# A change to a kernel

A Trainium2 kernel in raw Bass for eight cores. Each change is traced through the code before it is run; then its result is given, and at the end why.

## The inputs

From the reference program:

~~~python
kernel_name = 'mk_prb_d1_jaxref_1024_d5c7aa'
def setup_inputs(seed: int = 0):
    np.random.seed(seed)
    _w = jnp.asarray
    def _L0_attn_setup():
        import jax, jax.numpy as jnp
        import numpy as np
        B, S, D_IN, D_OUT, H = (4, 2048, 1024, 1024, 16)
        HD = D_OUT // H
        key = jax.random.key(seed)
        ks = jax.random.split(key, 6)
        s = 1.0 / np.sqrt(D_IN)
        return {'x': jax.random.normal(ks[0], (B, S, D_IN), dtype=jnp.float32), 'Wq': jax.random.uniform(ks[1], (D_IN, D_OUT), jnp.float32, -s, s), 'Wk': jax.random.uniform(ks[2], (D_IN, D_OUT), jnp.float32, -s, s), 'Wv': jax.random.uniform(ks[3], (D_IN, D_OUT), jnp.float32, -s, s), 'Wo': jax.random.uniform(ks[4], (D_OUT, D_OUT), jnp.float32, -s, s), 'bo': jax.random.uniform(ks[5], (D_OUT,), jnp.float32, -s, s)}
    _L0_attn_in = _L0_attn_setup()
    def _L0_ffn_setup():
        import jax, jax.numpy as jnp
        import numpy as np
        H = 1024
        I = 512
        E = 8
        K = 2
        SI = I * 2
        B, S = (2, 1024)
        def _mlp(x, gw, uw, dw):
            return jax.nn.silu(x @ gw.T) * (x @ uw.T) @ dw.T
        key = jax.random.key(seed)
        ks = jax.random.split(key, 9)
        s = 0.02
        return {'x': jax.random.normal(ks[0], (B, S, H), jnp.float32), 'gate_w': jax.random.normal(ks[1], (E, H), jnp.float32) * s, 'lb_bias': jnp.zeros((E,), jnp.float32), 'expert_gate_w': jax.random.normal(ks[2], (E, I, H), jnp.float32) * s, 'expert_up_w': jax.random.normal(ks[3], (E, I, H), jnp.float32) * s, 'expert_down_w': jax.random.normal(ks[4], (E, H, I), jnp.float32) * s, 'shared_gate_w': jax.random.normal(ks[5], (SI, H), jnp.float32) * s, 'shared_up_w': jax.random.normal(ks[6], (SI, H), jnp.float32) * s, 'shared_down_w': jax.random.normal(ks[7], (H, SI), jnp.float32) * s}
    _L0_ffn_in = _L0_ffn_setup()
    _d = {
        "L0_attn_x": _L0_attn_in["x"],
        "L0_attn_Wq": _L0_attn_in["Wq"],
        "L0_attn_Wk": _L0_attn_in["Wk"],
        "L0_attn_Wv": _L0_attn_in["Wv"],
        "L0_attn_Wo": _L0_attn_in["Wo"],
        "L0_attn_bo": _L0_attn_in["bo"],
        "L0_ffn_gate_w": _L0_ffn_in["gate_w"],
        "L0_ffn_lb_bias": _L0_ffn_in["lb_bias"],
        "L0_ffn_expert_gate_w": _L0_ffn_in["expert_gate_w"],
        "L0_ffn_expert_up_w": _L0_ffn_in["expert_up_w"],
        "L0_ffn_expert_down_w": _L0_ffn_in["expert_down_w"],
        "L0_ffn_shared_gate_w": _L0_ffn_in["shared_gate_w"],
        "L0_ffn_shared_up_w": _L0_ffn_in["shared_up_w"],
        "L0_ffn_shared_down_w": _L0_ffn_in["shared_down_w"],
    }
    _x0 = _d["L0_attn_x"]
    _d["L0_attn_x"] = jax.random.normal(jax.random.fold_in(jax.random.key(seed), 1), (2, 8192, 1024), dtype=_x0.dtype)
    del _x0
    return _d
~~~

## The kernel

This version passes the check below. Parts that the changes do not touch are left out, as marked.

~~~python
import numpy as np
import concourse.bass as bass
import concourse.bacc as bacc
import concourse.mybir as mybir
from concourse.bass_utils import run_bass_kernel_spmd
from contextlib import ExitStack
F32 = mybir.dt.float32
BF16 = mybir.dt.bfloat16
I32 = mybir.dt.int32
U32 = mybir.dt.uint32
AF = mybir.ActivationFunctionType
ALU = mybir.AluOpType
AX = mybir.AxisListType
D = 1024
NH = 16
HD = 64
NE = 8
IE = 512
EXP_SHIFT = 2.0
LN_EPS = 1e-5
def units_of(g):
    units = [[(kt, 0, 0)] for kt in range(16 * g)]
    units.append([(16 * g, 0, 0)])
    for a in range(1, 8):
        units.append([(16 * g + a, 32 * a, 0), (16 * g + 16 - a, 512 - 32 * a, 512 - 32 * a)])
    units.append([(16 * g + 8, 256, 0)])
    return units
class SelfCount:
    def __init__(self, eng, sem):
        self.eng = eng
        self.sem = sem
        self.n = 0
    def inc(self, ins):
        ins.then_inc(self.sem, 1)
        self.n += 1
    def settle(self):
        self.eng.wait_ge(self.sem, self.n)
def build_nc(S=8192):
    T = S // 4
    PFX = S
    NKT = PFX // 128
    NQT = T // 128
    NQB = T // 512
    NCH = S // 512
    NCHO = T // 512
    NT = 2 * S // 128
    NBLK = (2 * T - NE) // 256 + NE
    WE = 24 * IE
    UNITS = [units_of(g) for g in range(NQB)]
    NU = [len(u) for u in UNITS]
    NUH = sum(NU)
    NGRP = 8 * NQB
    nc = bacc.Bacc("TRN2", target_bir_lowering=False,
                   dynamic_dma_scratch_size=16384)
    x_b = nc.dram_tensor("x_b", [NCH, 128, 8 * 512], F32, kind="ExternalInput")
    x_o = nc.dram_tensor("x_o", [NCH, 128, 8 * 512], F32, kind="ExternalInput")
    x_own = nc.dram_tensor("x_own", [T, D], F32, kind="ExternalInput")
    wq = nc.dram_tensor("wq", [128, 8 * D], F32, kind="ExternalInput")
    wk = nc.dram_tensor("wk", [128, 8 * D], F32, kind="ExternalInput")
    wv = nc.dram_tensor("wv", [128, 8 * D], F32, kind="ExternalInput")
    wo = nc.dram_tensor("wo", [128, 8 * D], F32, kind="ExternalInput")
    bo = nc.dram_tensor("bo", [1, D], F32, kind="ExternalInput")
    gwT = nc.dram_tensor("gwT", [128, 8 * NE], F32, kind="ExternalInput")
    lb = nc.dram_tensor("lb", [1, NE], F32, kind="ExternalInput")
    wexp = nc.dram_tensor("wexp", [NE, 128, WE], F32, kind="ExternalInput")
    sgwT = nc.dram_tensor("sgwT", [128, 8 * 2 * IE], F32, kind="ExternalInput")
    suwT = nc.dram_tensor("suwT", [128, 8 * 2 * IE], F32, kind="ExternalInput")
    sdwT = nc.dram_tensor("sdwT", [128, 8 * D], F32, kind="ExternalInput")
    msk = nc.dram_tensor("msk", [128, 32], F32, kind="ExternalInput")
    y = nc.dram_tensor("y", [T, D], F32, kind="ExternalOutput")
    k_spill = nc.dram_tensor("k_spill", [8, 128, PFX], BF16, kind="Internal")
    v_spill = nc.dram_tensor("v_spill", [8, 128, NKT * 128], BF16, kind="Internal")
    wgu_d = nc.dram_tensor("wgu_d", [NE * 128, 16 * IE], BF16, kind="Internal")
    wdn_d = nc.dram_tensor("wdn_d", [NE * 128, 8 * IE], BF16, kind="Internal")
    xs = nc.dram_tensor("xs", [NBLK * 256, D], BF16, kind="Internal")
    ys = nc.dram_tensor("ys", [NBLK * 256, D], F32, kind="Internal")
    xsT_d = nc.dram_tensor("xsT_d", [NBLK, 128, 8 * 256], BF16, kind="Internal")
    r_spill = nc.dram_tensor("r_spill", [T, D], F32, kind="Internal")
    es = ExitStack()
    def sb(st, name, shape, dtype):
        return st.enter_context(nc.sbuf_tensor(name, shape, dtype))
    def ps(st, name, shape, dtype=F32):
        return st.enter_context(nc.psum_tensor(name, shape, dtype))
    def sem(name):
        return es.enter_context(nc.semaphore(name))
    ones_mat = sb(es, "ones_mat", [128, 128], BF16)
    ones_col_f = sb(es, "ones_col_f", [128, 1], F32)
    ones_row_f = sb(es, "ones_row_f", [1, 128], F32)
    ones_blk = sb(es, "ones_blk", [128, 32], BF16)
    sel_f = sb(es, "sel_f", [128, 128], F32)
    msk_sb = sb(es, "msk_sb", [128, 32], BF16)
    ones_row_bf = sb(es, "ones_row_bf", [1, 128], BF16)
    eps_col = sb(es, "eps_col", [128, 1], F32)
    lb_sb = sb(es, "lb_sb", [1, NE], F32)
    m1o = sb(es, "m1o", [128, NQT * NE], BF16)
    m2o = sb(es, "m2o", [128, NQT * NE], BF16)
    rs_o = sb(es, "rs_o", [128, NQT], F32)
    nm_o = sb(es, "nm_o", [128, NQT], F32)
    idx1 = sb(es, "idx1", [128, NQT], U32)
    idx2 = sb(es, "idx2", [128, NQT], U32)
    widx = sb(es, "widx", [128, NBLK], U32)
    coef1 = sb(es, "coef1", [128, NQT], F32)
    coef2 = sb(es, "coef2", [128, NQT], F32)
    ctmp = sb(es, "ctmp", [128, NQT * NE], F32)
    sc_row = sb(es, "sc_row", [1, 16], F32)
    wmean_row = sb(es, "wmean_row", [1, NE], F32)
    xn_own = sb(es, "xn_own", [128, 8 * T], BF16)
    QW = 8 * T + 8 * D
# ... lines 109 to 147 left out
        same = sb(m, "same", [128, NBLK], F32)
        mmo = sb(m, "mmo", [128, NQT * NE], BF16)
        nb8 = sb(m, "nb8", [128, NE], F32)
        cum8 = sb(m, "cum8", [128, NE], F32)
        off8 = sb(m, "off8", [128, NE], F32)
        tnm = sb(m, "tnm", [128, NT], F32)
        tvar = sb(m, "tvar", [128, NT], F32)
        trs = sb(m, "trs", [128, NT], F32)
        tr1 = sb(m, "tr1", [128, NT], F32)
        tr2 = sb(m, "tr2", [128, NT], F32)
        wsum = sb(m, "wsum", [128, 16], F32)
        lgt = xc[0]
        sgt = xc[1]
        m1t = x2[0][:, 0:NT * NE]
        m2t = x2[1][:, 0:NT * NE]
        pos = nm_sb[:, 0:NQT * NE]
        tot = nm_sb[:, NQT * NE:2 * NQT * NE]
        pk = nm_sb[:, 2 * NQT * NE:2 * NQT * NE + 2 * NQT]
        rs_t = nm_sb[:, 288:288 + 4 * NQT]
        nm_t = nm_sb[:, 288 + 4 * NQT:288 + 8 * NQT]
        base = rs_sb[:, 0:(NQT + 1) * NE]
        psSt = ps(m, "psSt", [128, 512])
        psM1 = ps(m, "psM1", [128, 512])
        psM2 = ps(m, "psM2", [128, 512])
        psTt = ps(m, "psTt", [128, 512])
        psK = [ps(m, f"psK{i}", [128, 512]) for i in range(2)]
        psV = [ps(m, f"psV{i}", [128, 512]) for i in range(2)]
    cw = sb(es, "cw", [128, 8 * T + 8 * D], BF16)
    ctxT = cw[:, 0:8 * T]
    wo_sb = cw[:, 8 * T:8 * T + 8 * D]
    with ExitStack() as m:
        l_sb = sb(m, "l_sb", [128, 512], F32)
        rl_sb = sb(m, "rl_sb", [128, 512], F32)
        xf = [sb(m, f"xf{i}", [128, D], F32) for i in range(2)]
        kring, vring = [], []
        for i in range(2):
            kring.append(sb(m, f"kring{i}", [128, PFX], BF16))
            vring.append(sb(m, f"vring{i}", [128, PFX], BF16))
        xt = [wq_sb[:, (5 + i) * 1024:(6 + i) * 1024] for i in range(3)]
        xst = wq_sb[:, 5 * 1024:7 * 1024]
        pt = [wq_sb[:, i * 1024:(i + 1) * 1024] for i in range(5)]
        psO = [ps(m, f"psO{i}", [128, 512]) for i in range(2)]
        psL = [ps(m, f"psL{i}", [128, 512]) for i in range(2)]
        psS = [ps(m, f"psS{i}", [128, 1024]) for i in range(2)]
    with ExitStack() as m:
        wgu = [qw[:, i * 16 * IE:(i + 1) * 16 * IE] for i in range(2)]
        wdn = [qw[:, (32 + 8 * i) * IE:(40 + 8 * i) * IE] for i in range(2)]
        sgw = cw[:, 0:8 * 2 * IE]
        suw = cw[:, 8 * 2 * IE:16 * 2 * IE]
        sdw = cw[:, 16 * 2 * IE:16 * 2 * IE + 8 * D]
        xr = [sb(m, f"xr{i}", [128, D], F32) for i in range(3)]
        xsT = [sb(m, f"xsT{i}", [128, 8 * 256], BF16) for i in range(2)]
        sg_buf = [sb(m, f"sg{i}", [128, 512], BF16) for i in range(2)]
        h_sb = [sb(m, f"h{i}", [128, 4 * 256], BF16) for i in range(2)]
        ysb = [sb(m, f"ysb{i}", [128, D], F32) for i in range(4)]
        hs_sb = [sb(m, f"hs{i}", [128, 8 * 512], BF16) for i in range(2)]
        gat = [sb(m, f"gat{i}", [128, D], F32) for i in range(4)]
        bo_sb = sb(m, "bo_sb", [1, D], BF16)
        xr = xr + gat
        psGx = [ps(m, f"psGx{i}", [128, 512]) for i in range(2)]
        psUx = [ps(m, f"psUx{i}", [128, 512]) for i in range(2)]
        psD = [ps(m, f"psD{i}", [128, 512]) for i in range(2)]
        psY = psD
        psWM = ps(m, "psWM", [128, NE])
    s_const = sem("s_const")
    s_sel = sem("s_sel")
    s_gw = sem("s_gw")
    s_smallw = sem("s_smallw")
    s_cs = sem("s_cs")
    s_csb = sem("s_csb")
    s_x0 = [sem(f"s_x0{i}") for i in range(2)]
    s_xb = [sem(f"s_xb{i}") for i in range(2)]
    s_xr = [sem(f"s_xr{i}") for i in range(2)]
    s_sq = sem("s_sq")
    s_strip = sem("s_strip")
    s_st = sem("s_st")
    s_bc = sem("s_bc")
    s_tt = sem("s_tt")
    s_ttc = sem("s_ttc")
    s_var = sem("s_var")
    s_std = sem("s_std")
    s_nrm = sem("s_nrm")
    s_xn = sem("s_xn")
    s_own = sem("s_own")
    s_wk = sem("s_wk")
    s_wv = sem("s_wv")
    s_wq = sem("s_wq")
    s_kmm = sem("s_kmm")
    s_kev = sem("s_kev")
    s_kst = [sem(f"s_kst{i}") for i in range(2)]
    s_vmm = sem("s_vmm")
    s_vev = sem("s_vev")
    s_vst = [sem(f"s_vst{i}") for i in range(2)]
    s_rvar = sem("s_rvar")
    s_rstd = sem("s_rstd")
    s_lg = sem("s_lg")
    s_sig = sem("s_sig")
    s_rt = sem("s_rt")
    s_ws = sem("s_ws")
    s_sc = sem("s_sc")
    s_wmean = sem("s_wmean")
    s_mm = sem("s_mm")
    s_disp = sem("s_disp")
    s_mmo = sem("s_mmo")
    s_cum = sem("s_cum")
    s_cumc = sem("s_cumc")
    s_idx = sem("s_idx")
    s_xf = [sem(f"s_xf{i}") for i in range(2)]
    s_xt = sem("s_xt")
    s_scat = [sem(f"s_scat{i}") for i in range(3)]
    s_zero = sem("s_zero")
    s_xst = sem("s_xst")
    s_xsd = sem("s_xsd")
    s_wbf = sem("s_wbf")
    s_ring = [sem(f"s_ring{i}") for i in range(2)]
    s_smm = sem("s_smm")
    s_exp = sem("s_exp")
    s_msk = sem("s_msk")
    s_pav = sem("s_pav")
    s_grp = sem("s_grp")
    s_lc = sem("s_lc")
    s_lb = sem("s_lb")
    s_rl = sem("s_rl")
    s_ctx = sem("s_ctx")
    s_xl = [sem(f"s_xl{i}") for i in range(7)]
    s_xst3 = [sem(f"s_xst3{i}") for i in range(7)]
    s_wo = sem("s_wo")
    s_bo = sem("s_bo")
    s_o = sem("s_o")
    s_r = sem("s_r")
    s_wmb = sem("s_wmb")
    s_coef = sem("s_coef")
    s_wgu = [sem(f"s_wgu{i}") for i in range(2)]
    s_wdn = [sem(f"s_wdn{i}") for i in range(2)]
    s_xsT = [sem(f"s_xsT{i}") for i in range(2)]
    s_gu = sem("s_gu")
    s_silu = sem("s_silu")
    s_h = sem("s_h")
    s_d = sem("s_d")
    s_ya = sem("s_ya")
    s_yv = sem("s_yv")
    s_yst = [sem(f"s_yst{i}") for i in range(4)]
    s_shw = sem("s_shw")
    s_shd = sem("s_shd")
    s_gat = [sem(f"s_gat{i}") for i in range(2)]
    s_c1 = sem("s_c1")
    s_c2 = sem("s_c2")
    NEV = (NBLK + 1) // 2
    def block_of(b):
        return b // 2 + NEV * (b % 2)
# ... lines 298 to 300 left out
    def beside(b):
        at, of = max(b - 4, 0), NBLK - 4
        return pieces[len(pieces) * at // of:len(pieces) * (at + 1) // of] if b >= 4 else []
    def slot(k):
        return k % 7 if k < NQT else (k - NQT) % 3
    def used(k):
        return sum(1 for i in range(k + 1) if slot(i) == slot(k))
# ... lines 308 to 319 left out
    def at_of(idx):
        ci = idx // 2
        if idx % 2 == 0:
            return max(2 * ci - 1, 0)
        return min(2 * ci + 2, 2 * NCH - 1)
    def own_loads(ci):
        return 16 * (ci // 2 + ci % 2)
    def unit0(q):
        return (q // NQB) * NUH + sum(NU[:q % NQB])
    def masked0(q, u):
        return 9 * q + u - (NU[q % NQB] - 9)
    def pool_program(g):
        def load_x(ci):
            g.dma_start(out=xch[ci % 2][:, :],
                        in_=bass.AP(x_b, ci * 128 * 4096, [[4096, 128], [1, 4096]])
                        ).then_inc(s_xb[ci % 2], 16)
        def load_r(ci):
            g.dma_start(out=xoth[ci % 2],
                        in_=bass.AP(x_o, ci * 128 * 4096, [[4096, 128], [1, 4096]])
                        ).then_inc(s_xr[ci % 2], 16)
        def load_half(dst, src, half, signal):
            g.dma_start(out=dst[:, half * 4096:(half + 1) * 4096],
                        in_=bass.AP(src, half * 4096, [[8 * D, 128], [1, 4096]])
                        ).then_inc(signal, 16)
        g.dma_start(out=gw_sb[:, :], in_=gwT[:, :]).then_inc(s_gw, 16)
# ... lines 345 to 396 left out
            if ci + 2 < NCH:
                g.wait_ge(s_strip, at_of(2 * ci) + 1)
                load_x(ci + 2)
                g.wait_ge(s_strip, at_of(2 * ci + 1) + 1)
                load_r(ci + 2)
            else:
                g.wait_ge(s_strip, at_of(2 * ci + 1) + 1)
                load_half(wq_sb, wq, ci % 2, s_wq)
        g.wait_ge(s_vev, 8 * NCH)
        g.wait_ge(s_idx, 3)
        g.wait_ge(s_kst[0], 16 * NCH)
        g.wait_ge(s_kst[1], 16 * NCH)
        g.wait_ge(s_vst[0], 16 * NCH)
        g.wait_ge(s_vst[1], 16 * NCH)
        load_half(wo_sb, wo, 0, s_wo)
        load_half(wo_sb, wo, 1, s_wo)
        g.wait_ge(s_zero, 16 * (NCH - 1))
        def scatter(tt):
            g.wait_ge(s_xt, tt + 1)
            for idx in (idx1, idx2):
                g.indirect_dma_start(
                    out=xs[:, :], out_offset=bass.IndirectOffsetOnAxis(ap=idx[:, tt:tt + 1], axis=0),
                    in_=xt[tt % 3], in_offset=None).then_inc(s_scat[tt % 3], 16)
        def round_weights(half):
            row = half * 64
            g.dma_start(out=bass.AP(wgu_d, row * 16 * IE, [[16 * IE, 64], [2048, 4], [1, 2048]]),
                        in_=bass.AP(wexp, row * WE, [[WE, 64], [2048, 4], [1, 2048]])
                        ).then_inc(s_wbf, 16)
            g.dma_start(out=bass.AP(wdn_d, row * 8 * IE, [[8 * IE, 64], [2048, 2], [1, 2048]]),
                        in_=bass.AP(wexp, row * WE + 16 * IE, [[WE, 64], [2048, 2], [1, 2048]])
                        ).then_inc(s_wbf, 16)
        for q in range(NGRP):
            for u in range(NU[q % NQB] - 9, NU[q % NQB]):
                n = unit0(q) + u
                at = 8 * T + (n % 5) * 1024
                g.wait_ge(s_exp, n + 1)
                unit = UNITS[q % NQB][u]
                if len(unit) == 1:
                    own = bass.AP(qw, at, [[QW, 128], [512, 2], [1, 32]])
                    by = bass.AP(msk_sb, 0, [[32, 128], [0, 2], [1, 32]])
                else:
                    own = bass.AP(qw, at, [[QW, 128], [512, 2], [unit[1][2], 2], [1, 32]])
                    by = bass.AP(msk_sb, 0, [[32, 128], [0, 2], [0, 2], [1, 32]])
                g.tensor_tensor(own, own, by, ALU.mult).then_inc(s_msk, 1)
            if 2 <= q < NQT + 2:
                scatter(q - 2)
            if q < 2 * NE:
                round_weights(q)
        g.wait_ge(s_pav, 8 * NUH)
        g.wait_ge(s_ctx, NGRP)
        g.dma_start(out=bo_sb[:, :], in_=bo[:, :]).then_inc(s_bo, 16)
        def load_gate_up(b):
            s = block_of(b)
            if b >= 2:
                g.wait_ge(s_gu, gu_at[("r", b - 2, 1)] + 1)
            g.indirect_dma_start(
                out=wgu[b % 2], out_offset=None, in_=wgu_d[:, :],
                in_offset=bass.IndirectOffsetOnAxis(ap=widx[:, s:s + 1], axis=0),
                bounds_check=NE * 128 - 1, oob_is_err=False).then_inc(s_wgu[b % 2], 16)
        def load_down(b):
            s = block_of(b)
            if b >= 2:
                g.wait_ge(s_d, 2 * d_at[("r", b - 2, 1)] + 2)
            g.indirect_dma_start(
                out=wdn[b % 2], out_offset=None, in_=wdn_d[:, :],
                in_offset=bass.IndirectOffsetOnAxis(ap=widx[:, s:s + 1], axis=0),
                bounds_check=NE * 128 - 1, oob_is_err=False).then_inc(s_wdn[b % 2], 16)
        g.wait_ge(s_wbf, 16 * 4 * NE)
        g.wait_ge(s_xsd, 16 * NBLK)
        for b in range(2):
            load_gate_up(b)
            load_down(b)
        g.wait_ge(s_o, 2 * NQT)
        for dst, src in ((sgw, sgwT), (suw, suwT), (sdw, sdwT)):
            g.dma_start(out=dst, in_=src[:, :]).then_inc(s_shw, 16)
        load_gate_up(2)
        for b in range(2, NBLK):
            if b + 1 < NBLK:
                load_gate_up(b + 1)
            load_down(b)
        for i in range(4):
            g.wait_ge(s_yst[i], 16 * len(range(i, 2 * NBLK, 4)))
        for i in range(3, 7):
            g.wait_ge(s_xst3[i], 16 * len(range(i, NQT, 7)))
        for tt in range(NQT):
            if tt >= 2:
                g.wait_ge(s_c1, tt - 1)
                g.wait_ge(s_c2, tt - 1)
            for k, idx in enumerate((idx1, idx2)):
                g.indirect_dma_start(
                    out=gat[2 * (tt % 2) + k][:, :], out_offset=None, in_=ys[:, :],
                    in_offset=bass.IndirectOffsetOnAxis(ap=idx[:, tt:tt + 1], axis=0)
                    ).then_inc(s_gat[tt % 2], 16)
    def pe_program(t):
        def strips(idx):
            ci, other = idx // 2, idx % 2
            n = at_of(idx)
            src = xoth[ci % 2] if other else xch[ci % 2]
            def sums(half):
                for dc in range(4 * half, 4 * half + 4):
                    at = 32 * (dc % 4)
                    t.matmul(psSt[at:at + 32, :], stat_w[:, dc * 32:(dc + 1) * 32],
                             src[:, dc * 512:(dc + 1) * 512], start=(dc < 4), stop=False,
                             tile_position=(0, at), skip_group_check=True)
            def sums_of_squares(half):
                t.wait_ge(s_sq, 2 * n + half + 1)
                for dc in range(4 * half, 4 * half + 4):
                    at = 32 * (dc % 4)
                    ins = t.matmul(psSt[at:at + 32, :], sq_w[:, :],
                                   x2[half][:, (dc % 4) * 512:(dc % 4 + 1) * 512],
                                   start=False, stop=(half == 1),
                                   tile_position=(0, at), skip_group_check=True)
                return ins
            if idx == 0:
# ... lines 511 to 525 left out
        def broadcast(ci):
            t.wait_ge(s_st, at_of(2 * ci) + 1)
            if ci:
                t.wait_ge(s_var, ci)
            t.matmul(psM1[:, :], sel_m[:, :], st_sb[:, :],
                     start=True, stop=True).then_inc(s_bc, 1)
            t.matmul(psM2[:, :], sel_q[:, :], st_sb[:, :],
                     start=True, stop=True).then_inc(s_bc, 1)
        def by_token(idx):
            n = at_of(idx)
            t.wait_ge(s_st, n + 1)
            if n:
                t.wait_ge(s_ttc, n)
            for j in range(4):
                ins = t.matmul(psTt[:, 10 * j:10 * j + 10], st_sb[:, 128 * j:128 * j + 128],
                               sel10[:, :], start=True, stop=True)
            ins.then_inc(s_tt, 1)
        def first_k_blocks():
            for p in range(4):
                t.wait_ge(s_xn, p + 1)
                for hp in range(2):
                    for dc in (2 * p, 2 * p + 1):
                        ins = t.matmul(psK[hp][:, :],
                                       wk_sb[:, dc * D + hp * 128: dc * D + hp * 128 + 128],
                                       xnp[0][:, dc * 512:(dc + 1) * 512],
                                       start=(dc == 0), stop=(dc == 7))
                    if p == 3:
                        ins.then_inc(s_kmm, 1)
        def k_block(ci, hp):
            n = ci * 8 + hp
            if n >= 2:
                t.wait_ge(s_kev, n - 1)
            for dc in range(8):
                ins = t.matmul(psK[n % 2][:, :],
                               wk_sb[:, dc * D + hp * 128: dc * D + hp * 128 + 128],
                               xnp[ci % 2][:, dc * 512:(dc + 1) * 512],
                               start=(dc == 0), stop=(dc == 7))
            ins.then_inc(s_kmm, 1)
        def v_block(ci, j):
            gi, jt = j // 4, j % 4
            n = ci * 8 + j
            if n >= 2:
                t.wait_ge(s_vev, n - 1)
            for dc in range(8):
                ins = t.matmul(psV[n % 2][:, :],
                               xnp[ci % 2][:, dc * 512 + jt * 128: dc * 512 + jt * 128 + 128],
                               wv_sb[:, dc * D + gi * 512: dc * D + gi * 512 + 512],
                               start=(dc == 0), stop=(dc == 7))
            ins.then_inc(s_vmm, 1)
# ... lines 575 to 614 left out
        def dispatch_counts():
            t.wait_ge(s_ws, 2)
            t.matmul(psM2[0:1, 0:16], ones_col_f[:, :], wsum[:, :],
                     start=True, stop=True).then_inc(s_sc, 1)
            t.wait_ge(s_mmo, 1)
            t.matmul(psTt[:, 0:NQT * NE], tri[:, :], mmo[:, :], start=True, stop=True)
            t.matmul(psM1[:, 0:NQT * NE], ones_mat[:, :], mmo[:, :],
                     start=True, stop=True).then_inc(s_cum, 1)
# ... lines 623 to 655 left out
        def context(q, u):
# ... lines 657 to 664 left out
            if u == 0 and q >= 2:
                t.wait_ge(s_ctx, q - 1)
            for kt, q0, c0 in UNITS[g][u]:
                for h in range(2):
# ... lines 669 to 673 left out
        def row_sums(q, u, strip):
            g = q % NQB
            n = unit0(q) + u
            for kt, q0, c0 in UNITS[g][u]:
                for h in range(2):
                    at = 32 * (strip + h)
                    ins = t.matmul(psL[q % 2][at:at + 32, q0:512], ones_blk[:, :],
                                   pt[n % 5][:, h * 512 + c0: h * 512 + c0 + 512 - q0],
                                   start=(u == strip // 2), stop=False, tile_position=(0, at),
                                   skip_group_check=True)
            return ins
        def close(q):
            g = q % NQB
            rows = 64 if g == 0 else 128
            t.wait_ge(s_lc, q + 1)
            t.matmul(psL[q % 2][:, :], sel_f[0:rows, :], l_sb[0:rows, :],
                     start=True, stop=True, skip_group_check=True).then_inc(s_lb, 1)
        order = [(q, u) for q in range(NGRP) for u in range(NU[q % NQB])]
        for n in range(len(order) + 5):
            if n < len(order):
# ... lines 694 to 702 left out
            else:
                for m in (n - 4, n - 3):
                    if 0 <= m < len(order):
                        q, u = order[m]
                        row_sums(q, u, 2 * (u % 2) if q % NQB else 0).then_inc(s_pav, 1)
                        if u == NU[q % NQB] - 1:
                            t.drain().then_inc(s_grp, 1)
                        if q >= 1 and u == 4:
                            close(q - 1)
        close(NGRP - 1)
        t.wait_ge(s_ctx, NGRP)
        t.wait_ge(s_wo, 32)
        for tt in range(NQT):
            for hc in range(2):
# ... lines 717 to 724 left out
                if n == 0:
                    t.wait_ge(s_bo, 16)
                t.matmul(psY[hc][:, :], ones_row_bf[:, :],
                         bo_sb[:, hc * 512: hc * 512 + 512], start=False,
                         stop=True).then_inc(s_o, 1)
        t.wait_ge(s_wmean, 4)
        t.matmul(psWM[:, :], ones_row_f[:, :], wmean_row[:, :],
                 start=True, stop=True).then_inc(s_wmb, 1)
        def gate_up(b):
# ... lines 734 to 736 left out
            for pair in range(2):
                n = gu_at[("r", b, pair)]
                if n >= 2:
                    t.wait_ge(s_silu, n - 1)
                    t.wait_ge(s_h, n - 1)
                for dst, at in ((psGx[n % 2], 0), (psUx[n % 2], 8 * IE)):
                    for half in range(2):
                        ic = 2 * pair + half
                        for dc in range(8):
                            col = at + dc * IE + ic * 128
                            ins = t.matmul(dst[:, half * 256:half * 256 + 256],
                                           wgu[w][:, col:col + 128],
                                           xsT[w][:, dc * 256:(dc + 1) * 256],
                                           start=(dc == 0), stop=(dc == 7))
                ins.then_inc(s_gu, 1)
        def down_free(d, hc):
            if d == 0:
                t.wait_ge(s_r, 2 * NQT)
            elif d_order[d - 1][0] == "r":
                before = sum(1 for item in d_order[:d] if item[0] == "r")
                if hc == 0:
                    t.wait_ge(s_ya, before)
                else:
                    t.wait_ge(s_yv, before)
            else:
                before = sum(1 for item in d_order[:d] if item[0] == "s")
                t.wait_ge(s_shd, 2 * (before - 1) + hc + 1)
# ... lines 764 to 776 left out
        def shared_gate_up(tb, ic):
            n = gu_at[("s", tb, ic)]
            t.wait_ge(s_silu, n - 1)
            t.wait_ge(s_h, n - 1)
            for dst, w in ((psGx[n % 2], sgw), (psUx[n % 2], suw)):
                for dc in range(8):
                    ins = t.matmul(dst[:, :],
                                   w[:, dc * 2 * IE + ic * 128: dc * 2 * IE + ic * 128 + 128],
                                   xn_own[:, dc * T + tb * 512: dc * T + tb * 512 + 512],
                                   start=(dc == 0), stop=(dc == 7))
            ins.then_inc(s_gu, 1)
        def shared_down(tb, j):
            t.wait_ge(s_h, gu_at[("s", tb, 7)] + 1)
            for hc in range(2):
                down_free(d_at[("s", tb, j)], hc)
                for ic in range(8):
                    ins = t.matmul(psD[hc][:, :],
                                   hs_sb[tb % 2][:, ic * 512 + j * 128: ic * 512 + j * 128 + 128],
                                   sdw[:, ic * D + hc * 512: ic * D + hc * 512 + 512],
                                   start=(ic == 0), stop=(ic == 7))
                ins.then_inc(s_d, 1)
        gate_up(0)
        for b in range(NBLK):
            if b + 1 < NBLK:
                gate_up(b + 1)
            for kind, tb, i in beside(b):
                if tb == 0 and kind == "gu":
                    t.wait_ge(s_shw, 48)
                if kind == "gu":
                    shared_gate_up(tb, i)
# ... lines 807 to 815 left out
    def act_program(a):
        def squares(idx, half):
            ci, other = idx // 2, idx % 2
            n = at_of(idx)
            if idx == 0:
                a.wait_ge(s_x0[half], 16)
            elif half == 0:
                if other:
                    a.wait_ge(s_xr[ci % 2], 16 * (ci // 2 + 1))
                else:
                    a.wait_ge(s_xb[ci % 2], own_loads(ci))
                a.wait_ge(s_strip, n)
            src = xoth[ci % 2] if other else xch[ci % 2]
            a.activation(x2[half][:, :], src[:, half * 2048:(half + 1) * 2048],
                         AF.Square).then_inc(s_sq, 1)
        def strip_copy(idx):
            n = at_of(idx)
            a.wait_ge(s_strip, n + 1)
            if n:
                a.wait_ge(s_tt, n)
            a.copy(st_sb[:, :], psSt[:, :]).then_inc(s_st, 1)
        def deviation(ci):
            a.wait_ge(s_var, ci + 1)
            a.activation(var_sb[:, :], var_sb[:, :], AF.Sqrt,
                         bias=eps_col[:, :]).then_inc(s_std, 1)
        def k_copy(ci, hp):
            n = ci * 8 + hp
            a.wait_ge(s_kmm, n + 1)
            if hp % 4 == 0 and ci:
                a.wait_ge(s_kst[hp // 4], 16 * ci)
            a.copy(kev[hp // 4][:, (hp % 4) * 512:(hp % 4) * 512 + 512],
                   psK[n % 2][:, :]).then_inc(s_kev, 1)
        def v_copy(ci, j):
            gi, jt = j // 4, j % 4
            n = ci * 8 + j
            a.wait_ge(s_vmm, n + 1)
            if jt == 0 and ci:
                a.wait_ge(s_vst[gi], 16 * ci)
            a.copy(bass.AP(vev[gi], jt * 128, [[2048, 128], [512, 4], [1, 128]]),
                   bass.AP(psV[n % 2], 0, [[512, 128], [128, 4], [1, 128]])
                   ).then_inc(s_vev, 1)
# ... lines 857 to 898 left out
        for n in range(8 * NCHO):
            hp, tc = n // NCHO, n % NCHO
            a.wait_ge(s_kmm, NCH * 8 + n + 1)
            a.copy(q_sb[:, hp * T + tc * 512: hp * T + tc * 512 + 512],
                   psK[n % 2][:, :]).then_inc(s_kev, 1)
        for q in range(NGRP):
            for u, unit in enumerate(UNITS[q % NQB]):
                n = unit0(q) + u
                wide = 512 - unit[0][1] if len(unit) == 1 else 512
                a.wait_ge(s_smm, n + 1)
                if n >= 5:
                    a.wait_ge(s_pav, n - 4)
                a.activation(bass.AP(qw, 8 * T + (n % 5) * 1024, [[QW, 128], [512, 2], [1, wide]]),
                             bass.AP(psS[n % 2], 0, [[1024, 128], [512, 2], [1, wide]]),
                             AF.Exp, scale=0.125, bias=-EXP_SHIFT).then_inc(s_exp, 1)
        def silu(n):
            gb = n % 2
            a.wait_ge(s_gu, n + 1)
            if n >= 2:
                a.wait_ge(s_h, n - 1)
            a.activation(sg_buf[gb][:, :], psGx[gb][:, :], AF.Silu).then_inc(s_silu, 1)
        def left_half(b, j):
            n = 2 * b + j
            a.wait_ge(s_d, 2 * d_at[("r", b, j)] + 1)
            if n >= 4:
                a.wait_ge(s_yst[n % 4], 16 * (n // 4))
            a.copy(ysb[n % 4][:, 0:512], psD[0][:, :]).then_inc(s_ya, 1)
# ... lines 926 to 938 left out
    def dve_program(v):
# ... lines 940 to 957 left out
        def token_copy(idx):
            v.wait_ge(s_tt, at_of(idx) + 1)
            v.tensor_copy(stt[:, idx * 40:idx * 40 + 40], psTt[:, 0:40]).then_inc(s_ttc, 1)
# ... lines 961 to 994 left out
        def col(k):
            return bass.AP(stt, k, [[NT * 10, 128], [10, NT]])
        def by_expert(tile):
            return bass.AP(tile, 0, [[NT, 128], [1, NT], [0, NE]])
        def grid(tile):
            return tile[:, 0:NT * NE].rearrange("p (t e) -> p t e", e=NE)
        def one_row(tile):
            return bass.AP(tile, 0, [[NE, 128], [0, NT], [1, NE]])
# ... lines 1003 to 1023 left out
        def first_of(mask):
            rt.inc(v.tensor_tensor(grid(lgt), grid(mask), one_row(desc8), ALU.mult))
            rt.settle()
            rt.inc(v.reduce_max(trd[:, :], grid(lgt), axis=AX.X))
            rt.settle()
            rt.inc(v.tensor_tensor(grid(mask), grid(lgt), by_expert(trd), ALU.is_equal))
            rt.settle()
# ... lines 1031 to 1045 left out
        first_of(m2t)
        for stat, dst in ((trs, rs_t), (tnm, nm_t)):
            rt.inc(v.tensor_copy(dst.rearrange("p (j t) -> p j t", j=4),
                                 bass.AP(stat, 0, [[NT, 128], [1, 4], [8, NQT]])))
        rt.settle()
# ... lines 1051 to 1073 left out
        dp.inc(v.tensor_scalar(lt64[:, :], lt64[:, :], 0.0, None, ALU.is_lt))
        v.wait_ge(s_mm, 256)
        v.tensor_tensor(mmo[:, :], m1o[:, :], m2o[:, :], ALU.add).then_inc(s_mmo, 1)
        dp.inc(v.memset(base[:, 0:NE], 0.0))
# ... lines 1078 to 1081 left out
        for tt in range(NQT):
# ... lines 1083 to 1137 left out
        v.tensor_tensor(wmean_row[:, :], sc_row[:, 0:8], sc_row[:, 8:16],
                        ALU.mult).then_inc(s_wmean, 1)
        for q in range(NGRP):
            hp, g = q // NQB, q % NQB
            rows = 64 if g == 0 else 128
            v.wait_ge(s_grp, q + 1)
            if q:
                v.wait_ge(s_lb, q)
            v.tensor_copy(l_sb[0:rows, :], psL[q % 2][0:rows, :]).then_inc(s_lc, 1)
            v.wait_ge(s_lb, q + 1)
            if q:
                v.wait_ge(s_ctx, q)
            v.reciprocal(rl_sb[:, :], psL[q % 2][:, :]).then_inc(s_rl, 1)
            v.wait_ge(s_rl, q + 1)
            v.tensor_tensor(ctxT[:, hp * T + g * 512: hp * T + g * 512 + 512],
                            psO[q % 2][:, :], rl_sb[:, :], ALU.mult).then_inc(s_ctx, 1)
            if 1 <= q <= NQT:
                tt = q - 1
                v.wait_ge(s_xf[tt % 2], 16 * (tt // 2 + 1))
                v.wait_ge(s_mm, 256)
                if tt >= 3:
                    v.wait_ge(s_scat[tt % 3], 32 * (tt // 3))
                v.tensor_scalar(xt[tt % 3], xf[tt % 2][:, :], rs_o[:, tt:tt + 1],
                                nm_o[:, tt:tt + 1], ALU.mult, ALU.add).then_inc(s_xt, 1)
        for n in range(NQT * 2):
            tt, hc = n // 2, n % 2
            if hc == 0:
                v.wait_ge(s_xl[slot(tt)], 16 * used(tt))
            v.wait_ge(s_o, n + 1)
            half = xr[slot(tt)][:, hc * 512:hc * 512 + 512]
            v.tensor_tensor(half, psY[hc][:, :], half, ALU.add).then_inc(s_r, 1)
        v.wait_ge(s_wmb, 1)
        tokens = ctmp.ap().rearrange("p (t e) -> p t e", e=NE)
        for k, (mask, coef) in enumerate(((m1o, coef1), (m2o, coef2))):
# ... lines 1172 to 1177 left out
            v.reduce_sum(coef[:, :], tokens, axis=AX.X).then_inc(s_coef, 1)
        def hidden(n, dst):
            v.wait_ge(s_silu, n + 1)
            v.tensor_tensor(dst, psUx[n % 2][:, :], sg_buf[n % 2][:, :],
                            ALU.mult).then_inc(s_h, 1)
        def expert_hidden(b):
            for pair in range(2):
                if b >= 2 and pair == 0:
                    v.wait_ge(s_d, 2 * d_at[("r", b - 2, 1)] + 2)
                hidden(gu_at[("r", b, pair)], h_sb[b % 2][:, pair * 512:pair * 512 + 512])
        def right_half(b, j):
            n = 2 * b + j
            v.wait_ge(s_d, 2 * d_at[("r", b, j)] + 2)
            if n >= 4:
                v.wait_ge(s_yst[n % 4], 16 * (n // 4))
            v.tensor_copy(ysb[n % 4][:, 512:1024], psD[1][:, :]).then_inc(s_yv, 1)
        def shared_hidden(tb, ic):
            if tb >= 2 and ic == 0:
                v.wait_ge(s_d, 2 * d_at[("s", tb - 2, 3)] + 2)
            hidden(gu_at[("s", tb, ic)], hs_sb[tb % 2][:, ic * 512:(ic + 1) * 512])
        def shared_add(tb, j):
            tt = tb * 4 + j
            k = NQT + tt
            v.wait_ge(s_xl[slot(k)], 16 * used(k))
            for hc in range(2):
                v.wait_ge(s_d, 2 * d_at[("s", tb, j)] + hc + 1)
                half = xr[slot(k)][:, hc * 512:hc * 512 + 512]
                v.tensor_tensor(half, psD[hc][:, :], half, ALU.add).then_inc(s_shd, 1)
# ... lines 1206 to 1216 left out
        HT = NQT // 2
        def choices(tt):
            k = NQT + HT + tt
            v.wait_ge(s_gat[tt % 2], 32 * (tt // 2 + 1))
            v.wait_ge(s_xl[slot(k)], 16 * used(k))
            v.scalar_tensor_tensor(xr[slot(k)][:, :], gat[2 * (tt % 2)][:, :], coef1[:, tt:tt + 1],
                                   xr[slot(k)][:, :], ALU.mult, ALU.add).then_inc(s_c1, 1)
            v.wait_ge(s_c1, tt + 1)
            v.scalar_tensor_tensor(xr[slot(k)][:, :], gat[2 * (tt % 2) + 1][:, :],
                                   coef2[:, tt:tt + 1],
                                   xr[slot(k)][:, :], ALU.mult, ALU.add).then_inc(s_c2, 1)
# ... lines 1228 to 1233 left out
        for tt in range(HT, NQT):
# ... lines 1235 to 1241 left out
    def sp_program(sy):
# ... lines 1243 to 1255 left out
                             ).then_inc(s_kst[half], 16)
            for half in range(2):
                sy.wait_ge(s_vev, 8 * ci + 4 * half + 4)
                sy.dma_start(out=bass.AP(v_spill, half * 4 * 128 * PFX + ci * 512,
                                         [[PFX, 128], [128 * PFX, 4], [1, 512]]),
                             in_=vev[half].ap().rearrange("p (h w) -> p h w", h=4)
                             ).then_inc(s_vst[half], 16)
        sy.wait_ge(s_ws, 1)
        for j in range(4):
            for mask, dst in ((x2[0], m1o), (x2[1], m2o)):
                sy.dma_start(out=dst[32 * j:32 * j + 32, :].rearrange("p (t e) -> p t e", e=NE),
                             in_=bass.AP(mask, j * NE, [[2048, 32], [8 * NE, NQT], [1, NE]])
                             ).then_inc(s_mm, 16)
            for stat, dst in ((rs_t, rs_o), (nm_t, nm_o)):
                sy.dma_start(out=dst[32 * j:32 * j + 32, :],
                             in_=stat[0:32, j * NQT:(j + 1) * NQT]).then_inc(s_mm, 16)
        for half in range(2):
            sy.wait_ge(s_kst[half], 16 * NCH)
            sy.wait_ge(s_vst[half], 16 * NCH)
        sy.wait_ge(s_own, NCH)
        sy.wait_ge(s_ws, 2)
        def load_pair(hp):
            rb = hp % 2
            if hp >= 2:
                sy.wait_ge(s_pav, NUH * (hp - 1))
            sy.dma_start(out=kring[rb][:, :],
                         in_=bass.AP(k_spill, hp * 128 * PFX, [[PFX, 128], [1, PFX]])
                         ).then_inc(s_ring[rb], 16)
            sy.dma_start(out=vring[rb][:, :],
                         in_=bass.AP(v_spill, hp * 128 * PFX, [[PFX, 128], [1, PFX]])
                         ).then_inc(s_ring[rb], 16)
        load_pair(0)
        sy.wait_ge(s_mm, 256)
        for tt in range(2):
            sy.dma_start(out=xf[tt][:, :], in_=x_own[tt * 128:(tt + 1) * 128, :]
                         ).then_inc(s_xf[tt], 16)
        sy.wait_ge(s_sc, 1)
        sy.wait_ge(s_idx, 3)
        sy.wait_ge(s_wmean, 1)
        load_pair(1)
        for tt in range(2, NQT):
            sy.wait_ge(s_xt, tt - 1)
            sy.dma_start(out=xf[tt % 2][:, :], in_=x_own[tt * 128:(tt + 1) * 128, :]
                         ).then_inc(s_xf[tt % 2], 16)
            if tt % NQB == NQB - 1:
                load_pair(tt // NQB + 2)
        for i in range(3):
            sy.wait_ge(s_scat[i], 32 * len(range(i, NQT, 3)))
        for b in range(NBLK):
            if b:
                sy.wait_ge(s_xsd, 16 * b)
            sy.dma_start(out=xst.rearrange("p (c t) -> p c t", c=8),
                         in_=xs[b * 256:(b + 1) * 256, :], transpose=True).then_inc(s_xst, 16)
            sy.wait_ge(s_xst, 16 * (b + 1))
            sy.dma_start(out=bass.AP(xsT_d, b * 128 * 2048, [[2048, 128], [1, 2048]]),
                         in_=xst).then_inc(s_xsd, 16)
            if b == NBLK // 4:
                load_pair(6)
            if b == 5 * NBLK // 8:
                load_pair(7)
        sy.wait_ge(s_pav, 8 * NUH)
        sy.wait_ge(s_ctx, NGRP)
        def tile_from(k):
            i = slot(k)
            if used(k) > 1:
                sy.wait_ge(s_xst3[i], 16 * (used(k) - 1))
            if k < NQT:
                src = x_own[k * 128:(k + 1) * 128, :]
            else:
                if k < NQT + HT:
                    tt, last = k - NQT, k - NQT
                else:
                    tt = k - NQT - HT
                    last = NQT + tt if tt < HT else tt
                sy.wait_ge(s_xst3[slot(last)], 16 * used(last))
                src = r_spill[tt * 128:(tt + 1) * 128, :]
            sy.dma_start(out=xr[i][:, :], in_=src).then_inc(s_xl[i], 16)
        HT = NQT // 2
        for k in range(7):
            tile_from(k)
        sy.wait_ge(s_xsd, 16 * NBLK)
        def load_inputs(b):
            w = b % 2
            if b >= 2:
                sy.wait_ge(s_gu, gu_at[("r", b - 2, 1)] + 1)
            sy.dma_start(out=xsT[w][:, :],
                         in_=bass.AP(xsT_d, block_of(b) * 128 * 2048, [[2048, 128], [1, 2048]])
                         ).then_inc(s_xsT[w], 16)
        load_inputs(0)
        load_inputs(1)
        for tt in range(NQT):
            sy.wait_ge(s_r, 2 * (tt + 1))
            sy.dma_start(out=r_spill[tt * 128:(tt + 1) * 128, :], in_=xr[slot(tt)][:, :]
                         ).then_inc(s_xst3[slot(tt)], 16)
            if tt + 7 < NQT:
                tile_from(tt + 7)
        def store_shared(tt):
            k = NQT + tt
            sy.wait_ge(s_shd, 2 * (tt + 1))
            sy.dma_start(out=r_spill[tt * 128:(tt + 1) * 128, :], in_=xr[slot(k)][:, :]
                         ).then_inc(s_xst3[slot(k)], 16)
            tile_from(k + 3)
        def store_outputs(b):
            for n in (2 * b, 2 * b + 1):
                sy.wait_ge(s_ya, n + 1)
                sy.wait_ge(s_yv, n + 1)
                row = block_of(b) * 256 + (n % 2) * 128
                sy.dma_start(out=ys[row:row + 128, :], in_=ysb[n % 4][:, :]
                             ).then_inc(s_yst[n % 4], 16)
        for b in range(NBLK):
            if b + 2 < NBLK:
                load_inputs(b + 2)
            if b == 4:
                for k in range(NQT, NQT + 3):
                    tile_from(k)
            for kind, tb, i in beside(b):
                if kind == "d":
                    store_shared(tb * 4 + i)
            store_outputs(b)
        for tt in range(NQT):
            k = NQT + HT + tt
            if tt < HT:
                sy.wait_ge(s_c2, tt + 1)
            else:
                sy.wait_ge(s_shd, 2 * (tt + 1))
            sy.dma_start(out=y[tt * 128:(tt + 1) * 128, :], in_=xr[slot(k)][:, :]
                         ).then_inc(s_xst3[slot(k)], 16)
            if tt + 3 < NQT:
                tile_from(k + 3)
        for k in range(2 * NQT + HT - 3, 2 * NQT + HT):
            sy.wait_ge(s_xst3[slot(k)], 16 * used(k))
    with es, nc.Block() as block:
        @block.tensor
        def _(t):
            pe_program(t)
        @block.vector
        def _(v):
            dve_program(v)
        @block.scalar
        def _(s):
            act_program(s)
        @block.gpsimd
        def _(g):
            pool_program(g)
        @block.sync
        def _(sy):
            sp_program(sy)
    nc.compile()
    return nc
def own_rows(p, S):
    return (np.arange(S // 128)[:, None] * 128 + 32 * p + np.arange(32)[None, :]).reshape(-1)
def make_in_maps(inputs):
    x = np.asarray(inputs["L0_attn_x"], np.float32)
    B, S, _ = x.shape
# ... lines 1410 to 1416 left out
    def by_part(w):
        w = np.asarray(w, np.float32)
        return np.ascontiguousarray(w.reshape(8, 128, -1).transpose(1, 0, 2).reshape(128, -1))
    def by_chunk(xt):
        return np.ascontiguousarray(
            xt.reshape(-1, 512, 8, 128).transpose(0, 3, 2, 1).reshape(-1, 128, 8 * 512))
    sgwT = by_part(np.asarray(inputs["L0_ffn_shared_gate_w"]).T)
    suwT = by_part(np.asarray(inputs["L0_ffn_shared_up_w"]).T)
    sdwT = by_part(np.asarray(inputs["L0_ffn_shared_down_w"]).T)
    shared = {
        "wq": by_part(inputs["L0_attn_Wq"]),
        "wk": by_part(inputs["L0_attn_Wk"]),
        "wv": by_part(inputs["L0_attn_Wv"]),
        "wo": by_part(inputs["L0_attn_Wo"]),
        "bo": np.asarray(inputs["L0_attn_bo"], np.float32).reshape(1, D),
        "gwT": by_part(gw.T),
        "lb": np.asarray(inputs["L0_ffn_lb_bias"], np.float32).reshape(1, NE),
        "wexp": wexp, "sgwT": sgwT, "suwT": suwT, "sdwT": sdwT,
    }
    maps = []
    for c in range(8):
# ... lines 1438 to 1441 left out
        m = dict(shared)
        m["x_own"] = np.ascontiguousarray(x[b, own_rows(p, S)])
        m["x_b"] = by_chunk(x[b, order.reshape(-1)])
        m["x_o"] = by_chunk(x[1 - b])
# ... lines 1446 to 1448 left out
def kernel(**inputs):
    x = np.asarray(inputs["L0_attn_x"])
    B, S, _ = x.shape
    nc = build_nc(S)
    in_maps = make_in_maps(inputs)
    res = run_bass_kernel_spmd(nc, in_maps, core_ids=list(range(8)))
    out = np.zeros((2, S, D), np.float32)
    for c in range(8):
        out[c // 4, own_rows(c % 4, S)] = res.results[c]["y"]
    return out
~~~

## The check

Each version is built for the chip and then run in the instruction-level simulator with its race detector on. The run must end, and the outputs must be finite and agree with the reference within bounds. A version can fail by a data race, a semaphore race, a deadlock, NaN or inf, wrong values, a read of memory that it has not written, or a refusal by the build. The simulator fills memory that was never written with NaN and refuses most reads of bytes that still belong to an earlier tile.

## Change 1, to the kernel above

~~~diff
--- before.py
+++ after.py
@@ -72,6 +72,7 @@
     v_spill = nc.dram_tensor("v_spill", [8, 128, NKT * 128], BF16, kind="Internal")
     wgu_d = nc.dram_tensor("wgu_d", [NE * 128, 16 * IE], BF16, kind="Internal")
     wdn_d = nc.dram_tensor("wdn_d", [NE * 128, 8 * IE], BF16, kind="Internal")
+    wsh_d = nc.dram_tensor("wsh_d", [3, 128, 8 * D], BF16, kind="Internal")
     xs = nc.dram_tensor("xs", [NBLK * 256, D], BF16, kind="Internal")
     ys = nc.dram_tensor("ys", [NBLK * 256, D], F32, kind="Internal")
     xsT_d = nc.dram_tensor("xsT_d", [NBLK, 128, 8 * 256], BF16, kind="Internal")
@@ -176,13 +177,13 @@
     ctxT = cw[:, 0:8 * T]
     wo_sb = cw[:, 8 * T:8 * T + 8 * D]
     with ExitStack() as m:
-        l_sb = sb(m, "l_sb", [128, 512], F32)
-        rl_sb = sb(m, "rl_sb", [128, 512], F32)
-        xf = [sb(m, f"xf{i}", [128, D], F32) for i in range(2)]
         kring, vring = [], []
         for i in range(2):
             kring.append(sb(m, f"kring{i}", [128, PFX], BF16))
             vring.append(sb(m, f"vring{i}", [128, PFX], BF16))
+        l_sb = sb(m, "l_sb", [128, 512], F32)
+        rl_sb = sb(m, "rl_sb", [128, 512], F32)
+        xf = [sb(m, f"xf{i}", [128, D], F32) for i in range(2)]
         xt = [wq_sb[:, (5 + i) * 1024:(6 + i) * 1024] for i in range(3)]
         xst = wq_sb[:, 5 * 1024:7 * 1024]
         pt = [wq_sb[:, i * 1024:(i + 1) * 1024] for i in range(5)]
@@ -196,13 +197,13 @@
         suw = cw[:, 8 * 2 * IE:16 * 2 * IE]
         sdw = cw[:, 16 * 2 * IE:16 * 2 * IE + 8 * D]
         xr = [sb(m, f"xr{i}", [128, D], F32) for i in range(3)]
+        gat = [sb(m, f"gat{i}", [128, D], F32) for i in range(4)]
+        bo_sb = sb(m, "bo_sb", [1, D], BF16)
         xsT = [sb(m, f"xsT{i}", [128, 8 * 256], BF16) for i in range(2)]
         sg_buf = [sb(m, f"sg{i}", [128, 512], BF16) for i in range(2)]
         h_sb = [sb(m, f"h{i}", [128, 4 * 256], BF16) for i in range(2)]
         ysb = [sb(m, f"ysb{i}", [128, D], F32) for i in range(4)]
         hs_sb = [sb(m, f"hs{i}", [128, 8 * 512], BF16) for i in range(2)]
-        gat = [sb(m, f"gat{i}", [128, D], F32) for i in range(4)]
-        bo_sb = sb(m, "bo_sb", [1, D], BF16)
         xr = xr + gat
         psGx = [ps(m, f"psGx{i}", [128, 512]) for i in range(2)]
         psUx = [ps(m, f"psUx{i}", [128, 512]) for i in range(2)]
@@ -259,6 +260,7 @@
     s_xst = sem("s_xst")
     s_xsd = sem("s_xsd")
     s_wbf = sem("s_wbf")
+    s_wsh = sem("s_wsh")
     s_ring = [sem(f"s_ring{i}") for i in range(2)]
     s_smm = sem("s_smm")
     s_exp = sem("s_exp")
@@ -425,6 +427,13 @@
             g.dma_start(out=bass.AP(wdn_d, row * 8 * IE, [[8 * IE, 64], [2048, 2], [1, 2048]]),
                         in_=bass.AP(wexp, row * WE + 16 * IE, [[WE, 64], [2048, 2], [1, 2048]])
                         ).then_inc(s_wbf, 16)
+        def round_shared(k):
+            src = (sgwT, suwT, sdwT)[k // 2]
+            at = k % 2 * 64 * 8 * D
+            g.dma_start(out=bass.AP(wsh_d, (k // 2) * 128 * 8 * D + at,
+                                    [[8 * D, 64], [2048, 4], [1, 2048]]),
+                        in_=bass.AP(src, at, [[8 * D, 64], [2048, 4], [1, 2048]])
+                        ).then_inc(s_wsh, 16)
         for q in range(NGRP):
             for u in range(NU[q % NQB] - 9, NU[q % NQB]):
                 n = unit0(q) + u
@@ -442,9 +451,12 @@
                 scatter(q - 2)
             if q < 2 * NE:
                 round_weights(q)
+            elif q < 2 * NE + 6:
+                round_shared(q - 2 * NE)
+            if q == NGRP - 3:
+                g.wait_ge(s_pav, 7 * NUH)
+                g.dma_start(out=bo_sb[:, :], in_=bo[:, :]).then_inc(s_bo, 16)
         g.wait_ge(s_pav, 8 * NUH)
-        g.wait_ge(s_ctx, NGRP)
-        g.dma_start(out=bo_sb[:, :], in_=bo[:, :]).then_inc(s_bo, 16)
         def load_gate_up(b):
             s = block_of(b)
             if b >= 2:
@@ -466,9 +478,6 @@
         for b in range(2):
             load_gate_up(b)
             load_down(b)
-        g.wait_ge(s_o, 2 * NQT)
-        for dst, src in ((sgw, sgwT), (suw, suwT), (sdw, sdwT)):
-            g.dma_start(out=dst, in_=src[:, :]).then_inc(s_shw, 16)
         load_gate_up(2)
         for b in range(2, NBLK):
             if b + 1 < NBLK:
@@ -1284,8 +1293,8 @@
             sy.dma_start(out=vring[rb][:, :],
                          in_=bass.AP(v_spill, hp * 128 * PFX, [[PFX, 128], [1, PFX]])
                          ).then_inc(s_ring[rb], 16)
+        sy.wait_ge(s_mm, 256)
         load_pair(0)
-        sy.wait_ge(s_mm, 256)
         for tt in range(2):
             sy.dma_start(out=xf[tt][:, :], in_=x_own[tt * 128:(tt + 1) * 128, :]
                          ).then_inc(s_xf[tt], 16)
@@ -1313,8 +1322,7 @@
                 load_pair(6)
             if b == 5 * NBLK // 8:
                 load_pair(7)
-        sy.wait_ge(s_pav, 8 * NUH)
-        sy.wait_ge(s_ctx, NGRP)
+        sy.wait_ge(s_pav, 7 * NUH)
         def tile_from(k):
             i = slot(k)
             if used(k) > 1:
@@ -1333,6 +1341,8 @@
         HT = NQT // 2
         for k in range(7):
             tile_from(k)
+        sy.wait_ge(s_pav, 8 * NUH)
+        sy.wait_ge(s_ctx, NGRP)
         sy.wait_ge(s_xsd, 16 * NBLK)
         def load_inputs(b):
             w = b % 2
@@ -1365,6 +1375,13 @@
         for b in range(NBLK):
             if b + 2 < NBLK:
                 load_inputs(b + 2)
+            if b == 0:
+                sy.wait_ge(s_o, 2 * NQT)
+                sy.wait_ge(s_wsh, 96)
+            if b < 3:
+                sy.dma_start(out=(sgw, suw, sdw)[b],
+                             in_=bass.AP(wsh_d, b * 128 * 8 * D, [[8 * D, 128], [1, 8 * D]])
+                             ).then_inc(s_shw, 16)
             if b == 4:
                 for k in range(NQT, NQT + 3):
                     tile_from(k)
~~~

### Trace

1. The hunks in order.
 - `wsh_d`, DRAM bf16 `[3, 128, 8192]`, is new.
 - The attention tiles now run `kring`/`vring` first, then `l_sb`, `rl_sb`, `xf`.
 - `gat` and `bo_sb` move up behind `xr[0..2]`.
 - `s_wsh` is new.
 - `round_shared(k)` is new on Pool, for q = 16..21.
 - The `bo_sb` load moves to `q == NGRP - 3` with `wait_ge(s_pav, 7 * NUH)`. Pool's `s_ctx` wait goes.
 - Pool's `s_o` wait and three shared loads go.
 - `load_pair(0)` moves below the `s_mm` wait.
 - The seven first `tile_from` calls need `s_pav` 7*NUH only. The waits on 8*NUH and `s_ctx` come after them.
 - SP loads `sgw`, `suw`, `sdw` from `wsh_d` at b = 0, 1, 2.

2. Constants at S=8192: T=2048, NQT=16, NQB=4, NGRP=32, NCH=16, NBLK=(4096-8)//256+8=23. `cw` is 24576 bf16, or 48 KiB.

3. Attention offsets, counted from the end of `cw`: kring0 0-16K, vring0 16-32K, kring1 32-48K, vring1 48-64K, `l_sb` 64-66K, `rl_sb` 66-68K, `xf` 68-76K. FFN offsets: `xr` 0-12K, `gat` 12-28K, `bo_sb` 28-30K, `xsT` 30-38K, `sg_buf` 38-40K, `h_sb` 40-44K, `ysb` 44-60K, `hs_sb` 60-76K. Both phases end at 76K, as before, because only the order changed. Space is unchanged.

4. Can the early `tile_from(0..6)` overwrite a ring in use? `xr[0..6]` covers 0-28K, inside kring0 and vring0. Head pair 6 is the last user, since `rb = hp % 2`, and pair 7 uses 32-64K. `s_pav` rises once per unit on `row_sums`, so 7*NUH covers every unit of pairs 0..6. `load_pair(hp)` relies on `s_pav, NUH * (hp - 1)`, which for a notional pair 8 gives the same 7*NUH. The Trainium skill (TensorE page) states that matmuls start and complete in program order, so an increment on a later matmul covers earlier ones. The exact place of `context` is partly left out, but the ring rule depends on the same relation. The load into vring0 finished before PE read it. This closes.

5. `bo_sb` at 28-30K is in vring0, under the same threshold. Could Pool stall at q=29? That point lies after the masks of q=29. Of the masks, reaching 7*NUH needs only those of the groups q<=27, which are already issued. Masks for q=30 and 31 are not needed for it. PE later waits `s_bo` 16, one increment. No cycle.

6. Pool lost `s_ctx, NGRP`. Its next writes are `wgu` (qw elements 0..16383, the q tile) and `wdn` (16384..24575, holding `pt`, `xt`, `xst`). The remaining waits are `s_pav` 8*NUH for q and pt readers, `s_wbf` for the weights in DRAM, and `s_xsd` 16*23 for the xst transfers. `s_xsd` also follows the scatters, which SP awaited. `s_ctx` guarded psO, `rl_sb` and `ctxT`, none of them in qw. Pool's write to `gat` comes after all `s_yst` and `s_xst3[3..6]`. Closed.

7. `xsT` at 30-38K crosses vring0 and kring1. `load_inputs(0)` follows SP's `s_pav, 8 * NUH` and `s_ctx, NGRP`. `sg_buf`, `h_sb`, `ysb` and `hs_sb` are written only downstream of gate-up matmuls that need `xsT`. `l_sb`, `rl_sb` and `xf` under `hs_sb` are finished by then, since `s_ctx` 32 ends group 31 and the last `xt` was produced at q=16.

8. `round_shared`: k=0..5, tensor k//2, half k%2. The source offset is half*64*8192, and the destination adds (k//2)*128*8192. The pattern `[[8192,64],[2048,4],[1,2048]]` fills 64 full rows. For k=5 it ends at 3*128*8192, exactly the tensor. All three sources are `[128, 8192]`. The f32 to bf16 cast is on GpSimd, which the Trainium skill's DMA page requires. Six increments of 16 give 96, and SP waits for 96, the full sum. Every byte is written before the first read.

9. The SP loads are bf16 to bf16, `[128, 8192]` each, with no cast. They overwrite `ctxT` and `wo_sb`. At b=0 `s_o, 2 * NQT` covers all 32 output-projection groups. SP had already waited for `s_r` 32. `suw` at b=1 and `sdw` at b=2 inherit that wait. PE's first `beside` work is at b=4, behind `s_shw, 48` = 3*16. SP reaches b=2 after `store_outputs(1)`, which needs PE blocks 0 and 1 and the gate-up of block 2. Before PE's b=4, SP needs nothing that waits on shared weights. No cycle.

10. Pool's `load_gate_up(2)` now runs without `s_o`, but it keeps `s_gu, gu_at[("r", 0, 1)] + 1` for wgu[0], and `load_down(2)` keeps its `s_d` wait. The inputs in DRAM were awaited through `s_wbf`. Closed.

11. The reordered attention tiles also alias the first phase. From the start of that phase, `cw` takes 0-48K, so the new ranges are kring0 48-64K, vring0 64-80K, kring1 80-96K, vring1 96-112K, `l_sb`/`rl_sb` 112-116K, `xf` 116-124K. The old ranges were `l_sb`/`rl_sb` 48-52K, `xf` 52-60K, kring0 60-76K, vring0 76-92K, kring1 92-108K, vring1 108-124K.
 - 52-60K was already written by `xf` after `s_mm`, and `load_pair(0)` now waits for `s_mm` too. 48-52K is newly reached at that moment.
 - 60-80K was already written without `s_mm`.
 - 80-112K is written after `s_sc`, `s_idx` 3 and `s_wmean`, no weaker than before.
 - 116-124K was written after those three waits and is now written by `xf` after `s_mm, 256` without them.

12. Does a dispatch tile lie in 116-124K? DVE writes `mmo` after `s_mm, 256`, with nothing ordering it against SP's `xf` load. The printed tail is `same` 92 B, `mmo` 256 B, three of 32 B, five of 512 B and `wsum` 64 B, about 3 KiB at the end of the phase. A collision needs that phase to reach past roughly 117 KiB. Lines 109 to 147 hold the earlier tiles and are left out. The visible uses suggest wk, wv, xch and xnp at 16 each, x2, kev and vev at 8 each, stt 5, and statistics rows and `xc` besides, giving some 105 to 118 KiB, less if some are views of qw. The total cannot be formed, so no collision is shown.

13. `l_sb` at 112K is written by DVE after its own dispatch work. That work awaits PE's reads of `mmo` before the indices exist, and `s_grp` follows PE's program order. The 48-52K window is open only for a dispatch tile that precedes the tail, and none is printed there. Nothing contradicts the deliberate move of `load_pair(0)`.

14. Forecast: the handoffs of rings, shared weights, bias and index tiles all close with full counts. The riskiest access is the early `xf` load at its new address, against dispatch tiles at the end of the first phase. `sy.wait_ge(s_mm, 256)` is the line ahead of it, and it suffices if the tail lies below 116K. If it does not, the failure would be a data race. The printed lines favour a pass.

Verdict before the run: it passes the check (chance of passing: 74 in 100).

### Result

The version failed with a data race.

~~~text
RaceCondition: Single-core race (core 0)
WRITE(xf0) without proper synchronization with prior op WRITE(mmo) which is DVE instruction #278, but this WRITE is only synchronized with DVE instructions through #275. The current op is SDMA packets on HWDGE queue of SP (qSPDynamicHW) engines 0,1,2,3,4,5,6,7,8,9,10,11,12,13,14,15 (#97 on engine 0).
Prior Instruction I-17637 : DVE TensorTensor wait:S[s_mm]>=256 out=[dt.bfloat16@mmo_set:[[128, 128], [1, 128]]] in=[dt.bfloat16@m1o_set:[[128, 128], [1, 128]], dt.bfloat16@m2o_set:[[128, 128], [1, 128]]] op=AluOpType.add  update:S[s_mmo]++1
Current Instruction I-24381 :  SP DMACopy out=[dt.float32@xf0_set:[[1024, 128], [1, 1024]]] in=[dt.float32@x_own_set:[[1024, 128], [1, 1024]]] queue=qSPDynamicHW mode=Copy oob_is_err=True cce_op=AluOpType.bypass single_packet=False ant_dge_precooked=True  update:S[s_xf0]+=16
~~~

## Trying a fix

Step 12 found this fault: `xf0`, loaded after `sy.wait_ge(s_mm, 256)` alone, is ordered only through DVE #275, while #278 writes `mmo`. `xf` must wait for `s_sc`, `s_idx` and `s_wmean`, as `vring1` did in that range; both tiles need it.

~~~diff
--- before.py
+++ after.py
@@ -1296,10 +1296,10 @@
         sy.wait_ge(s_mm, 256)
         load_pair(0)
+        sy.wait_ge(s_sc, 1)
+        sy.wait_ge(s_idx, 3)
+        sy.wait_ge(s_wmean, 1)
         for tt in range(2):
             sy.dma_start(out=xf[tt][:, :], in_=x_own[tt * 128:(tt + 1) * 128, :]
                          ).then_inc(s_xf[tt], 16)
-        sy.wait_ge(s_sc, 1)
-        sy.wait_ge(s_idx, 3)
-        sy.wait_ge(s_wmean, 1)
         load_pair(1)
         for tt in range(2, NQT):
~~~

The three waits put both `xf` writes behind the dispatch work, the order the old `vring1` had over the same bytes. DVE first needs `xf` at q=1, after it has raised `s_wmean`, so no cycle arises, and no count or tile size changes. A hidden fault may remain: `kring0` now covers 48-52K after `s_mm` only, and `l_sb` and `rl_sb` have new neighbours in the first phase. Those keep the chance below certainty. Chance of passing: 84 in 100.

The patched version passed the check.

The pass confirms that the moved `xf` loads no longer race; no chip ran the patched version. It is a cure and keeps the new layout. It gives up the overlap of these loads with the dispatch work. "`xf` must wait for `s_sc`, `s_idx` and `s_wmean`" is stricter than `mmo` is shown to need. `s_idx` 3 seems to be enough: as step 13 reads it, the indices come after PE's reads of `mmo`. The lines that raise `s_idx` are left out, so neither this nor "behind the dispatch work" can be checked in full, and the pass does not show which of the three waits is needed. "alone", and "only" for `kring0`, are false too: SP had also awaited `s_ws` 2. "both tiles need it" is not shown, since the message names only `xf0`.

## Why change 1 failed

Two engines released by one semaphore are not ordered with each other. Before the change, `vring1` in that range waited for DVE's later `s_wmean`. The Trainium skill (Architecture, The Big Picture) calls unsynced access to the same memory a real hazard. A DMA landing between DVE's write and PE's read of the mask sums would corrupt them, and a DVE write landing after the DMA would damage `xf0`. No run shows which would occur.

The trace in hindsight. Step 12 went wrong. It set down the exact pair, then let an estimated total of 105 to 118 KiB close it with "no collision is shown". For `mmo` its threshold was also low: 2720 bytes of tiles follow `mmo`, so `mmo` reaches 116K only if the phase ends past about 118.7K.

The printed code gave a better test than the sum. The old `kring1` and `vring1` covered 92-124K, and SP waited for `s_sc`, `s_idx` 3 and `s_wmean` right before `load_pair(1)`. Those waits fit the late dispatch tiles, and step 11 had just found that 116-124K lost all three.

Step 13 used "the deliberate move of `load_pair(0)`" as support. That move covers `kring0` and `vring0` only and says nothing of `xf`. Step 14's "The printed lines favour a pass" therefore does not follow. The patched version leaves `load_pair(0)` where the change put it and passes.

To carry over. When tiles are reordered over an earlier phase's memory, list for each address range the waits ahead of its first write before and after. A range that loses waits stays open until the old tiles' last writers and readers are ordered, and a semaphore that also releases such a writer does not order it.
